# A change to a kernel

A Trainium2 kernel in Tile for eight cores. Each change is traced through the code before it is run; then its result is given, and at the end why.

## The inputs

From the reference program:

~~~python
kernel_name = 'mk_decoder_postln_d1_seqx_r8_4dee4f'
~~~

The reference program's inputs, by name, type and shape, before any split over the cores:

~~~text
x: bfloat16 [16, 56, 128]
ctx_768: bfloat16 [16, 1500, 96]
L0_attn_in_proj_w: bfloat16 [128, 288]
L0_attn_conv_w: bfloat16 [4, 1, 288]
L0_attn_conv_b: bfloat16 [288]
L0_attn_theta: bfloat16 [1, 1, 32, 4, 4]
L0_attn_decay_slopes: bfloat16 [28]
L0_attn_anchor_slopes: bfloat16 [4]
L0_attn_score_scale: bfloat16 [32]
L0_attn_deriv_logits: bfloat16 [3]
L0_attn_norm_scale: bfloat16 [32]
L0_attn_W_re: bfloat16 [16, 4]
L0_attn_W_im: bfloat16 [16, 4]
L0_attn_out_proj_w: bfloat16 [128, 128]
L0_xattn_Wq: bfloat16 [128, 128]
L0_xattn_bq: bfloat16 [128]
L0_xattn_Wk: bfloat16 [96, 128]
L0_xattn_bk: bfloat16 [128]
L0_xattn_Wv: bfloat16 [96, 128]
L0_xattn_bv: bfloat16 [128]
L0_ffn_Wr: bfloat16 [8, 128]
L0_ffn_br: bfloat16 [8]
L0_ffn_W1: bfloat16 [8, 512, 128]
L0_ffn_b1: bfloat16 [8, 512]
L0_ffn_W2: bfloat16 [8, 128, 512]
L0_ffn_b2: bfloat16 [8, 128]
L0_ffn_gamma: bfloat16 [128]
L0_ffn_beta: bfloat16 [128]
~~~

## The kernel

This version passes the check below.

~~~python
import math
import concourse.bass as bass
import concourse.tile as tile
from concourse import mybir
ACT = mybir.ActivationFunctionType
OP = mybir.AluOpType
AX = mybir.AxisListType
F32 = mybir.dt.float32
F16 = mybir.dt.float16
BF = mybir.dt.bfloat16
E = mybir.EngineType
U32 = mybir.dt.uint32
I32 = mybir.dt.int32
SHARD = ("core_a", "core_b", "hbm")
MAGIC = 12582912.0
TWO_PI = 6.283185
T = 128
def input_shard_spec():
    return {
        "x": (SHARD, None, None),
        "ctx_768": (SHARD, None, None),
        "L0_ffn_W1": (SHARD, None, None),
        "L0_ffn_b1": (SHARD, None),
        "L0_ffn_W2": (SHARD, None, None),
    }
def bcast(ap, parts):
    return ap.unsqueeze(0).broadcast_to([parts] + list(ap.shape))
def kernel(tc: tile.TileContext, ins: dict, outs: list) -> None:
    nc = tc.nc
    V, S, G, PE, SY = nc.vector, nc.scalar, nc.gpsimd, nc.tensor, nc.sync
    ins = {k: v[tuple(slice(None) for _ in v.shape)] for k, v in ins.items()}
    A = {k[8:]: v for k, v in ins.items() if k.startswith("L0_attn_")}
    X = {k[9:]: v for k, v in ins.items() if k.startswith("L0_xattn_")}
    Fn = {k[7:]: v for k, v in ins.items() if k.startswith("L0_ffn_")}
    x_in, ctx_in, out = ins["x"], ins["ctx_768"], outs[0][:, :, :]
    groups = [list(range(8))]
    with (
        tc.tile_pool(name="sb", bufs=1) as sb,
        tc.tile_pool(name="ps", bufs=4, space=bass.MemoryType.PSUM) as psf,
        tc.tile_pool(name="psb", bufs=3, space=bass.MemoryType.PSUM) as psb,
        tc.tile_pool(name="psw", bufs=1, space=bass.MemoryType.PSUM) as psw,
        tc.manual_schedule(engines={E.PE, E.Activation, E.DVE, E.SP}),
    ):
        def st(shape, dt, name):
            return sb.tile(shape, dt, name=name)
        def pt(shape, dt, name):
            return psf.tile(shape, dt, name=name, tag="f")
        def pb(shape, dt, name):
            return psb.tile(shape, dt, name=name, tag="b")
        cw = st([128, 4, 288], BF, "cw")
        SY.dma_start(out=cw[:], in_=bcast(A["conv_w"].rearrange("j o c -> j (o c)"), 128))
        w_in = st([128, 288], BF, "w_in")
        S.dma_start(out=w_in[:], in_=A["in_proj_w"])
        S.preload_act_table_set("natural_log_exp_and_others")
        x_bf = st([56, 2, 128], BF, "x_bf")
        SY.dma_start(out=x_bf[:], in_=x_in.rearrange("b l d -> l b d"))
        sl = st([T, 32], BF, "sl")
        SY.dma_start(out=sl[:, 0:28], in_=bcast(A["decay_slopes"], T))
        SY.dma_start(out=sl[:, 28:32], in_=bcast(A["anchor_slopes"], T))
        ssc = st([T, 32], BF, "ssc")
        SY.dma_start(out=ssc[:], in_=bcast(A["score_scale"], T))
        dl = st([T, 3], BF, "dl")
        SY.dma_start(out=dl[:], in_=bcast(A["deriv_logits"], T))
        th = st([T, 512], BF, "th")
        SY.dma_start(out=th[:], in_=bcast(A["theta"].flatten(), T))
        wq = st([128, 128], BF, "wq")
        SY.dma_start(out=wq[:], in_=X["Wq"])
        wk = st([96, 128], BF, "wk")
        SY.dma_start(out=wk[:], in_=X["Wk"])
        wo = st([128, 128], BF, "wo")
        SY.dma_start(out=wo[:], in_=A["out_proj_w"])
        w1 = st([128, 4, 128], BF, "w1")
        SY.dma_start(out=w1[:], in_=Fn["W1"].rearrange("e (p c) d -> p (e c) d", c=4))
        b1 = st([128, 4], BF, "b1")
        SY.dma_start(out=b1[:], in_=Fn["b1"].rearrange("e (p c) -> p (e c)", c=4))
        ctr = st([125, 2, 12, 96], BF, "ctr")
        SY.dma_start(out=ctr[:].rearrange("p b c d -> p b (c d)"), in_=ctx_in.rearrange("b (p c) d -> p b (c d)", c=12))
        w2 = st([128, 512], BF, "w2")
        SY.dma_start(out=w2[:], in_=Fn["W2"].rearrange("e d f -> d (e f)"))
        bq = st([128, 1], BF, "bq")
        SY.dma_start(out=bq[:], in_=X["bq"].unsqueeze(1))
        wv = st([96, 128], BF, "wv")
        SY.dma_start(out=wv[:], in_=X["Wv"])
        bvb = st([T, 128], BF, "bvb")
        SY.dma_start(out=bvb[:], in_=bcast(X["bv"], T))
        wr = st([8, 128], BF, "wr")
        SY.dma_start(out=wr[:], in_=Fn["Wr"])
        br = st([T, 8], BF, "br")
        SY.dma_start(out=br[:], in_=bcast(Fn["br"], T))
        b2 = st([8, 128], BF, "b2")
        SY.dma_start(out=b2[:], in_=Fn["b2"])
        gam = st([T, 128], BF, "gam")
        SY.dma_start(out=gam[:], in_=bcast(Fn["gamma"], T))
        bet = st([T, 128], BF, "bet")
        SY.dma_start(out=bet[:], in_=bcast(Fn["beta"], T))
        pool_order = tc.manual_schedule(engines={E.Pool})
        pool_order.__enter__()
        wz = st([128, 128], BF, "wz")
        V.memset(wz[:], 0.0)
        p_warm = psw.tile([128, 128], F32, name="p_warm")
        def warm(n):
            for _ in range(n):
                PE.matmul(p_warm[:], wz[:], wz[:], start=True, stop=True)
        idb = st([128, 128], BF, "idb")
        V.memset(idb[:], 1.0)
        G.affine_select(out=idb[:], in_=idb[:], pattern=[[1, 128]], compare_op=OP.is_equal,
                        fill=0.0, base=0, channel_multiplier=-1)
        par = st([T, 1], I32, "par")
        G.iota(par[:], pattern=[[0, 1]], base=0, channel_multiplier=1)
        cb = st([1, 288], BF, "cb")
        G.dma_start(out=cb[:], in_=A["conv_b"].unsqueeze(0))
        wri = st([4, 2, 16], BF, "wri")
        for r, k in enumerate(("W_re", "W_im")):
            G.dma_start(out=wri[:, r], in_=A[k].rearrange("(h m) o -> h (m o)", h=4))
        nsb = st([4, 2, 4], BF, "nsb")
        G.dma_start(out=nsb[:], in_=A["norm_scale"].rearrange("(r h m) -> h r m", r=2, h=4))
        xT = st([128, 131], BF, "xT")
        V.memset(xT[:], 0.0)
        ones = st([1, 128], BF, "ones")
        V.memset(ones[:], 1.0)
        epst = st([128, 1], F32, "epst")
        V.memset(epst[:], 1e-5)
        hpi = st([T, 1], F32, "hpi")
        V.memset(hpi[:], math.pi / 2)
        lnb = st([128, 1], F32, "lnb")
        V.memset(lnb[:], -10.0 * math.log(2.0))
        x2b = st([T, 128], BF, "x2b")
        V.memset(x2b[:, 127:128], 1.0)
        tri = st([T, T], BF, "tri")
        V.memset(tri[:], 1.0)
        blk = st([128, 32, 4], BF, "blk")
        V.memset(blk[:], 1.0)
        pos0 = st([T, 1], I32, "pos0")
        V.tensor_scalar(pos0[:], par[:], 63, None, OP.bitwise_and)
        npos = st([T, 32], F32, "npos")
        V.tensor_scalar(npos[:, 0:28], pos0[:].broadcast_to([T, 28]), 55.0, -55.0, OP.min, OP.add)
        V.tensor_scalar(npos[:, 28:32], pos0[:].broadcast_to([T, 4]), 55.0, -1.0, OP.min, OP.mult)
        sel = st([4, 32, 4], BF, "sel")
        V.tensor_scalar(sel[:], idb[0:4, 0:4].unsqueeze(1).broadcast_to([4, 32, 4]), -1.0, None, OP.mult)
        cen = st([128, 128], BF, "cen")
        V.tensor_scalar(cen[:], idb[:], -1.0 / 128, None, OP.add)
        idf = st([128, 128], F32, "idf")
        V.tensor_copy(idf[:], idb[:])
        G.affine_select(out=tri[:], in_=tri[:], pattern=[[1, T]], compare_op=OP.is_ge,
                        fill=0.0, base=0, channel_multiplier=-1)
        G.memset(tri[0:64, 64:128], 0.0)
        wjg = st([128, 4, 128], BF, "wjg")
        G.tensor_tensor(wjg[:], w_in[:, 128:256].unsqueeze(1).broadcast_to([128, 4, 128]), cw[:, :, 128:256], OP.mult)
        G.affine_select(out=blk[:], in_=blk[:], pattern=[[-4, 32], [0, 4]], compare_op=OP.is_ge,
                        fill=0.0, base=0, channel_multiplier=1)
        G.affine_select(out=blk[:], in_=blk[:], pattern=[[4, 32], [0, 4]], compare_op=OP.is_ge,
                        fill=0.0, base=3, channel_multiplier=-1)
        wns4 = st([4, 8, 4], BF, "wns4")
        G.tensor_tensor(wns4[:], wri[:].rearrange("p r (m o) -> p (r m) o", o=4),
                        nsb[:].rearrange("p r m -> p (r m)").unsqueeze(2).broadcast_to([4, 8, 4]), OP.mult)
        p_wn = pb([128, 32], F32, "p_wn")
        wns = st([128, 8, 4], BF, "wns")
        bd = st([128, 8, 32, 4], BF, "bd")
        wn_mm = lambda: PE.matmul(p_wn[:], sel[:].rearrange("p k h -> p (k h)"), wns4[:].rearrange("p r o -> p (r o)"), start=True, stop=True)
        wn_cp = lambda: V.tensor_copy(wns[:].rearrange("p r o -> p (r o)"), p_wn[:])
        def pool_bd(r):
            G.tensor_tensor(bd[:, 4 * r:4 * r + 4], blk[:].unsqueeze(1).broadcast_to([128, 4, 32, 4]),
                            wns[:, 4 * r:4 * r + 4].unsqueeze(2).broadcast_to([128, 4, 32, 4]), OP.mult)
        w1m = st([128, 4, 128], BF, "w1m")
        def make_w1m():
            G.tensor_tensor(w1m[:, :, 0:127], w1[:, :, 0:127], w1[:, :, 127:128].broadcast_to([128, 4, 127]), OP.subtract)
            G.tensor_copy(w1m[:, :, 127], b1[:])
        bqx = st([128, 128], BF, "bqx")
        iot = st([T, 8], F32, "iot")
        warm(20)
        p_xT = pt([128, 2, 64], BF, "p_xT")
        for b in range(2):
            PE.transpose(p_xT[:, b, 0:56], x_bf[:, b], idb[0:56, 0:56])
        wjx = st([128, 4, 128], BF, "wjx")
        wjs = st([128, 4, 32], BF, "wjs")
        V.tensor_tensor(wjs[:], w_in[:, 256:288].unsqueeze(1).broadcast_to([128, 4, 32]), cw[:, :, 256:288], OP.mult)
        V.tensor_tensor(wjx[:], w_in[:, 0:128].unsqueeze(1).broadcast_to([128, 4, 128]), cw[:, :, 0:128], OP.mult)
        V.tensor_copy(xT[:, 3:131].rearrange("d (b l) -> d b l", b=2)[:, :, 0:56], p_xT[:, :, 0:56])
        xTv = xT[:, 3:131]
        na = st([T, 32], F32, "na")
        V.scalar_tensor_tensor(na[:], sl[:], -1.0, sl[:], OP.mult, OP.min)
        p_sr = pb([T, 32], F32, "p_sr")
        p_x = pt([T, 128], F32, "p_x")
        p_g = pt([128, T], F32, "p_g")
        warm(4)
        for j in range(4):
            PE.matmul(p_sr[:], xT[:, j:j + T], wjs[:, j], start=j == 0, stop=False)
        PE.matmul(p_sr[:], ones[:], cb[:, 256:288], start=False, stop=True)
        PE.matmul(p_x[:], ones[:], cb[:, 0:128], start=True, stop=False)
        for j in range(4):
            PE.matmul(p_x[:], xT[:, j:j + T], wjx[:, j], start=False, stop=j == 3)
        xv = p_x[:]
        warm(6)
        spe = st([T, 32], F32, "spe")
        S.activation(spe[:], na[:], ACT.Exp)
        spl = st([T, 32], F32, "spl")
        S.activation(spl[:], spe[:], ACT.Ln, bias=1.0)
        dmx = st([T, 1], F32, "dmx")
        V.tensor_reduce(dmx[:], dl[:], AX.X, OP.max, negate=True)
        s1 = st([T, 32], F32, "s1")
        V.tensor_tensor(s1[:], p_sr[:], ssc[:], OP.mult)
        sp = st([T, 32], F32, "sp")
        V.scalar_tensor_tensor(sp[:], sl[:], 0.0, spl[:], OP.max, OP.add)
        s2 = st([T, 32], F32, "s2")
        V.tensor_scalar(s2[:], s1[:], 20.0, -20.0, OP.min, OP.max)
        dec = st([T, 32], F32, "dec")
        V.tensor_tensor(dec[:], sp[:], npos[:], OP.mult)
        arg = st([T, 32], F32, "arg")
        V.tensor_tensor(arg[:], dec[:], s2[:], OP.add)
        de = st([T, 3], F32, "de")
        dsum = st([T, 1], F32, "dsum")
        S.activation(de[:], dl[:], ACT.Exp, bias=dmx[:], accum_out=dsum[:])
        pwx = st([T, 32, 4], BF, "pwx")
        S.activation(pwx[:], arg[:].unsqueeze(2).broadcast_to([T, 32, 4]), ACT.Exp)
        S.preload_act_table_set("silu_and_others")
        ph = st([T, 4, 128], F32, "ph")
        rr = st([T, 4, 128], F32, "rr")
        uu = st([T, 4, 128], F16, "uu")
        ua = st([T, 4, 128], F16, "ua")
        sc = st([T, 2, 2, 2, 128], BF, "sc")
        rem = st([T, 2, 4, 128], BF, "rem")
        thv = th[:].rearrange("t (k m) -> t m k", m=4)
        hsl = [slice(0, 2), slice(2, 4)]
        i16 = mybir.dt.int16
        for hs in hsl:
            V.scalar_tensor_tensor(ph[:, hs], xv.unsqueeze(1).broadcast_to([T, 2, 128]), 1.0 / (2 * math.pi), thv[:, hs], OP.mult, OP.mult)
        for hs in hsl:
            V.tensor_scalar(rr[:, hs], ph[:, hs], MAGIC, MAGIC, OP.add, OP.subtract)
        pl = st([T, 128], F32, "pl")
        pl2 = st([T, 128], F32, "pl2")
        pp = st([T, 128], BF, "pp")
        V.tensor_tensor(uu[:, 0:2], ph[:, 0:2], rr[:, 0:2], OP.subtract)
        V.tensor_scalar(pl[:], xv, de[:, 2:3], de[:, 1:2], OP.mult, OP.subtract)
        V.tensor_scalar(ua[:, 0:2].bitcast(i16), uu[:, 0:2].bitcast(i16), 0x7FFF, None, OP.bitwise_and)
        V.tensor_tensor(uu[:, 2:4], ph[:, 2:4], rr[:, 2:4], OP.subtract)
        V.tensor_tensor(pl2[:], pl[:], xv, OP.mult)
        V.tensor_scalar(ua[:, 2:4].bitcast(i16), uu[:, 2:4].bitcast(i16), 0x7FFF, None, OP.bitwise_and)
        for h, hs in enumerate(hsl):
            S.activation(sc[:, h, 1], uu[:, hs], ACT.Sin, scale=TWO_PI)
            S.activation(sc[:, h, 0], ua[:, hs], ACT.Sin, scale=-TWO_PI, bias=hpi[:])
        scl = 1.0 / math.sqrt(128.0)
        p_den = pt([128, T], F32, "p_den")
        PE.matmul(p_den[:], pwx[:].rearrange("t k h -> t (k h)"), tri[:], start=True, stop=True)
        warm(3)
        for j in range(4):
            PE.matmul(p_g[:], wjg[:, j], xT[:, j:j + T], start=j == 0, stop=False)
        PE.matmul(p_g[:], cb[:, 128:256], ones[:], start=False, stop=True)
        ctxT = st([96, 3, 2, 4, 125], BF, "ctxT")
        def ctx_tr(i):
            p = pb([96, 2, 4, 128], BF, f"p_t{i}")
            for b in range(2):
                for c in range(4):
                    PE.transpose(p[:, b, c, 0:125], ctr[:, b, 4 * i + c], idb[0:125, 0:125])
            return p
        p_w3 = pb([128, 3, 128], F32, "p_w3")
        PE.matmul(p_w3[:, 0], wq[:], cen[:], start=True, stop=True)
        PE.matmul(p_w3[:, 1], wo[:], idb[:], start=True, stop=True)
        PE.matmul(p_w3[:, 2, 0:96], wk[:], idb[0:96, 0:96], start=True, stop=True)
        wn_mm()
        warm(11)
        wn_cp()
        V.scalar_tensor_tensor(pp[:], pl2[:], de[:, 0:1], pwx[:].rearrange("t k h -> t (k h)"), OP.subtract, OP.mult)
        pool_bd(0)
        pool_bd(1)
        G.tensor_copy(bqx[:], bq[:].broadcast_to([128, 128]))
        make_w1m()
        wrc = st([8, 128], F32, "wrc")
        wrm = st([8, 2], F32, "wrm")
        wrT = st([128, 8], F32, "wrT")
        G.iota(iot[:], pattern=[[1, 8]], base=0, channel_multiplier=0, allow_small_or_imprecise_dtypes=True)
        pool_order.__exit__(None, None, None)
        gt = st([128, T], F32, "gt")
        S.activation(gt[:], p_g[:], ACT.Silu)
        w3 = st([128, 3, 128], BF, "w3")
        wqT, woT, wkT = w3[:, 0], w3[:, 1], w3[:, 2, 0:96]
        S.copy(w3[:].rearrange("p a b -> p (a b)")[:, 0:352], p_w3[:].rearrange("p a b -> p (a b)")[:, 0:352])
        S.preload_act_table_set("natural_log_exp_and_others")
        for h in range(2):
            V.tensor_tensor(rem[:, h], sc[:, h].rearrange("t r m k -> t (r m) k"), pp[:].unsqueeze(1).broadcast_to([T, 4, 128]), OP.mult)
        dn = st([128, T], F32, "dn")
        V.tensor_scalar(dn[:], p_den[:], 1e-4, dsum[:], OP.max, OP.mult)
        dn3 = st([128, T], F32, "dn3")
        num = st([128, 2, 4, T], BF, "num")
        sq = st([128, 2, 4, T], BF, "sq")
        p_n = []
        for h in range(2):
            p = pt([128, 4, T], F32, f"p_n{h}")
            for m in range(4):
                PE.matmul(p[:, m], rem[:, h, m], tri[:], start=True, stop=True)
            p_n.append(p)
        p_a = pb([128, 96], F32, "p_a")
        PE.matmul(p_a[:], wqT, wkT, start=True, stop=True)
        wa = st([128, 96], BF, "wa")
        p_t0 = ctx_tr(0)
        V.tensor_copy(num[:, 0], p_n[0][:])
        S.activation(sq[:, 1], p_n[1][:], ACT.Square)
        V.scalar_tensor_tensor(dn3[:], dn[:], 32e-5, dn[:], OP.mult, OP.mult)
        V.tensor_tensor(sq[:, 0], num[:, 0], num[:, 0], OP.mult)
        V.tensor_copy(num[:, 1], p_n[1][:])
        S.copy(wa[:], p_a[:])
        warm(6)
        p_y = pt([128, T], F32, "p_y")
        p_ms = pt([128, T], F32, "p_ms")
        blkf = blk[:].rearrange("p k o -> p (k o)")
        order = [(h, r, m) for h in range(2) for r in range(2) for m in range(2)]
        def y_mm(h):
            for n, (r, m) in enumerate([(0, 0), (0, 1), (1, 0), (1, 1)]):
                PE.matmul(p_y[:], bd[:, 4 * r + 2 * h + m].rearrange("p k o -> p (k o)"), num[:, h, 2 * r + m],
                          start=h == 0 and n == 0, stop=h == 1 and n == 3)
        PE.matmul(p_ms[:], idf[:], dn3[:], start=True, stop=False)
        for n in range(4):
            PE.matmul(p_ms[:], blkf, sq[:, 0, n], start=False, stop=False)
        for n in range(4):
            PE.matmul(p_ms[:], blkf, sq[:, 1, n], start=False, stop=n == 3)
        y_mm(0)
        y_mm(1)
        p_b = pb([128, 2, 96], F32, "p_b")
        PE.matmul(p_b[:, 0], woT, wa[:], start=True, stop=True)
        PE.matmul(p_b[:, 1], bqx[:], wkT, start=True, stop=True)
        V.tensor_copy(ctxT[:, 0], p_t0[:, :, :, 0:125])
        V.tensor_reduce(wrm[:, 0:1], wr[:], AX.X, OP.add)
        V.tensor_scalar(wrm[:, 1:2], wrm[:, 0:1], -1.0 / 128, None, OP.mult)
        V.tensor_scalar(wrc[:], wr[:], wrm[:, 1:2], None, OP.add)
        wsh = st([128, 8, 128], BF, "wsh")
        wall = st([128, 8, 8, 128], BF, "wall")
        cwo = st([128, 2, 96], BF, "cwo")
        lv = st([128, T], F32, "lv")
        S.activation(lv[:], p_ms[:], ACT.Ln, scale=2.0 ** -25)
        gr = st([128, T], F32, "gr")
        S.activation(gr[:], lv[:], ACT.Exp, scale=-0.5, bias=lnb[:])
        S.copy(cwo[:], p_b[:])
        yg0 = st([128, T], F32, "yg0")
        V.tensor_tensor(yg0[:], p_y[:], gt[:], OP.mult)
        yg = st([128, T], BF, "yg")
        V.tensor_tensor(yg[:], yg0[:], gr[:], OP.mult)
        p_o = pt([T, 128], F32, "p_o")
        PE.matmul(p_o[:], xTv, idb[:], start=True, stop=False)
        p_q = pt([96, T], F32, "p_q")
        PE.matmul(p_q[:], wa[:], xTv, start=True, stop=False)
        p_t1 = ctx_tr(1)
        PE.matmul(p_o[:], yg[:], wo[:], start=False, stop=True)
        PE.matmul(p_q[:], cwo[:, 0], yg[:], start=False, stop=False)
        p_t2 = ctx_tr(2)
        cnt = [0]
        def stats(src):
            i = cnt[0] = cnt[0] + 1
            bs = st([T, 6], F32, f"bs{i}")
            V.bn_stats(bs[:], src)
            mv = st([T, 2], F32, f"mv{i}")
            V.bn_aggr(mv[:], bs[:])
            l = st([T, 1], F32, f"ll{i}")
            S.activation(l[:], mv[:, 1:2], ACT.Ln, bias=epst[:])
            return mv, l
        def rstd(l):
            rs = st([T, 1], F32, f"rs{cnt[0]}")
            S.activation(rs[:], l[:], ACT.Exp, scale=-0.5)
            return rs
        mv1, l1 = stats(p_o[:])
        p_wr = pb([128, 8], F32, "p_wr")
        PE.transpose(p_wr[:], wrc[:], idf[0:8, 0:8])
        V.tensor_copy(ctxT[:, 1], p_t1[:, :, :, 0:125])
        sd1 = st([T, 1], F32, "sd1")
        S.activation(sd1[:], l1[:], ACT.Exp, scale=0.5)
        rs1 = rstd(l1)
        p_w = pb([128, 8, 128], BF, "p_w")
        zc = st([T, 96], BF, "zc")
        V.tensor_scalar(zc[:], cwo[:, 1], sd1[:], None, OP.mult)
        PE.matmul(p_q[:], zc[:], idb[:], start=False, stop=True)
        for c in range(4):
            PE.transpose(p_w[:, c], w1m[:, c], idb[:])
            PE.transpose(p_w[:, 4 + c], w2[:, c::4], idb[:])
        S.copy(ctxT[:, 2], p_t2[:, :, :, 0:125])
        qk = st([96, T], BF, "qk")
        V.tensor_scalar(qk[:], p_q[:], scl, None, OP.mult)
        V.tensor_copy(wrT[:], p_wr[:])
        S.copy(wsh[:], p_w[:])
        with tc.collective(replica_groups=groups, shared_outs=[wall[:]], sems=1) as cc:
            (recv,) = cc.sems
            inc = cc.remote_dma_broadcast_einops(wall[:].rearrange("p e c f -> p e (c f)"), wsh[:].rearrange("p c f -> p (c f)"),
                                                 remote_sem=recv, repeat="R p f -> S p R f")
            cc.wait_inc(recv, inc, acquire=[wall[:]])
        nm = st([T, 3], F32, "nm")
        nb = st([T, 3], F32, "nb")
        ssum = st([T, 3], F32, "ssum")
        ex = st([T, 12, 125], BF, "ex")
        exT = st([125, 12, T], BF, "exT")
        octT = st([96, 3, T], BF, "octT")
        x1 = st([T, 128], F32, "x1")
        x1v = st([T, 128], F32, "x1v")
        p_O = []
        p_s = []
        def scores(i):
            p = pt([T, 500], F32, f"p_s{i}")
            for b in range(2):
                PE.matmul(p[64 * b:64 * b + 64], qk[:, 64 * b:64 * b + 64], ctxT[:, i, b].rearrange("d c p -> d (c p)"), start=True, stop=True)
            p_s.append(p)
        def smax(i):
            V.tensor_reduce(nm[:, i:i + 1], p_s[i][:], AX.X, OP.max, negate=True)
            if i == 0:
                V.tensor_tensor(nb[:, 0:1], nm[:, 0:1], rs1[:], OP.mult)
            else:
                V.scalar_tensor_tensor(nb[:, i:i + 1], nm[:, i:i + 1], rs1[:], nb[:, i - 1:i], OP.mult, OP.min)
        def sexp(i):
            S.activation(ex[:, 4 * i:4 * i + 4].rearrange("q c p -> q (c p)"), p_s[i][:], ACT.Exp, bias=nb[:, i:i + 1],
                         scale=rs1[:], accum_out=ssum[:, i:i + 1])
        p_e = []
        def extr(i):
            p = pb([125, 4, T], BF, f"p_e{i}")
            for c in range(4):
                PE.transpose(p[:, c], ex[:, 4 * i + c], idb[:])
            p_e.append(p)
        p_oc = []
        def pctx(i):
            p = pt([96, T], F32, f"p_oc{i}")
            for b in range(2):
                for c in range(4):
                    PE.matmul(p[:, 64 * b:64 * b + 64], ctr[:, b, 4 * i + c], exT[:, 4 * i + c, 64 * b:64 * b + 64], start=c == 0, stop=c == 3)
            p_oc.append(p)
        def pv(i):
            p = pt([T, 128], F32, f"p_O{i}")
            PE.matmul(p[:], octT[:, i], wv[:], start=True, stop=True)
            p_O.append(p)
        V.tensor_scalar(x1[:], p_o[:], mv1[:, 0:1], rs1[:], OP.subtract, OP.mult)
        V.tensor_tensor(x1v[:], x1[:], bvb[:], OP.add)
        scores(0)
        scores(1)
        scores(2)
        warm(10)
        smax(0)
        sexp(0)
        smax(1)
        sexp(1)
        smax(2)
        sexp(2)
        extr(0)
        warm(6)
        V.tensor_copy(exT[:, 0:4], p_e[0][:])
        extr(1)
        warm(2)
        V.tensor_copy(exT[:, 4:8], p_e[1][:])
        ff = st([T, 2], F32, "ff")
        S.activation(ff[:], nb[:, 0:2], ACT.Exp, scale=-1.0, bias=nb[:, 2:3])
        pctx(0)
        warm(3)
        extr(2)
        S.copy(octT[:, 0], p_oc[0][:])
        pctx(1)
        sa = st([T, 3], F32, "sa")
        V.scalar_tensor_tensor(sa[:, 0:1], ssum[:, 0:1], ff[:, 0:1], ssum[:, 2:3], OP.mult, OP.add)
        V.scalar_tensor_tensor(sa[:, 1:2], ssum[:, 1:2], ff[:, 1:2], sa[:, 0:1], OP.mult, OP.add)
        V.tensor_copy(exT[:, 8:12], p_e[2][:])
        S.copy(octT[:, 1], p_oc[1][:])
        V.reciprocal(sa[:, 2:3], sa[:, 1:2])
        fr = st([T, 2], F32, "fr")
        V.tensor_scalar(fr[:], ff[:], sa[:, 2:3], None, OP.mult)
        pv(0)
        pctx(2)
        pv(1)
        S.copy(octT[:, 2], p_oc[2][:])
        a0 = st([T, 128], F32, "a0")
        V.scalar_tensor_tensor(a0[:], p_O[0][:], fr[:, 0:1], x1v[:], OP.mult, OP.add)
        a1 = st([T, 128], F32, "a1")
        V.scalar_tensor_tensor(a1[:], p_O[1][:], fr[:, 1:2], a0[:], OP.mult, OP.add)
        warm(3)
        pv(2)
        r2 = st([T, 128], F32, "r2")
        V.scalar_tensor_tensor(r2[:], p_O[2][:], sa[:, 2:3], a1[:], OP.mult, OP.add)
        mv2, l2 = stats(r2[:])
        p_r2 = pb([128, T], F32, "p_r2")
        PE.transpose(p_r2[:], r2[:], idf[:])
        warm(9)
        r2T = st([128, T], F32, "r2T")
        V.tensor_copy(r2T[:], p_r2[:])
        rs2 = rstd(l2)
        p_lg = pb([T, 8], F32, "p_lg")
        PE.matmul(p_lg[:], r2T[:], wrT[:], start=True, stop=True)
        V.tensor_scalar(x2b[:, 0:127], r2[:, 0:127], mv2[:, 0:1], rs2[:], OP.subtract, OP.mult)
        x2 = st([T, 128], F32, "x2")
        warm(8)
        p_x2b = pt([128, T], BF, "p_x2b")
        PE.transpose(p_x2b[:], x2b[:], idb[:])
        x2T = st([128, T], BF, "x2T")
        S.copy(x2T[:], p_x2b[:])
        hT = st([128, 8, 4, T], BF, "hT")
        p_h = [None] * 8
        def first(e):
            p_h[e] = pt([128, 4, T], F32, f"p_h{e}")
            for c in range(4):
                PE.matmul(p_h[e][:, c], wall[:, e, c], x2T[:], start=True, stop=True)
        def relu(e, eng):
            if eng is S:
                S.activation(hT[:, e], p_h[e][:], ACT.Relu)
            else:
                V.tensor_scalar(hT[:, e], p_h[e][:], 0.0, None, OP.max)
        p_oe = [None] * 8
        def second(e):
            p_oe[e] = pb([T, 128], F32, f"p_oe{e}")
            for c in range(4):
                PE.matmul(p_oe[e][:], hT[:, e, c], wall[:, e, 4 + c], start=c == 0, stop=c == 3)
        x2 = st([T, 128], F32, "x2")
        xbt = st([T, 128], F32, "xbt")
        lg = st([T, 8], F32, "lg")
        V.scalar_tensor_tensor(lg[:], p_lg[:], rs2[:], br[:], OP.mult, OP.add)
        mx = st([T, 8], F32, "mx")
        V.max(mx[:], lg[:])
        nm1 = st([T, 1], F32, "nm1")
        V.tensor_scalar(nm1[:], mx[:, 0:1], -1.0, None, OP.mult)
        ix = st([T, 8], U32, "ix")
        V.max_index(ix[:], mx[:], lg[:])
        ew = st([T, 1], F32, "ew")
        S.activation(ew[:], mx[:, 1:2], ACT.Exp, bias=nm1[:])
        V.tensor_scalar(x2[:], r2[:], mv2[:, 0:1], rs2[:], OP.subtract, OP.mult)
        G.tensor_tensor(xbt[:], x2[:], bet[:], OP.add)
        ixf = st([T, 2], F32, "ixf")
        V.tensor_copy(ixf[:], ix[:, 0:2])
        ra = st([T, 8], F32, "ra")
        rb = st([T, 8], F32, "rb")
        rw = st([T, 8], F32, "rw")
        rwb = st([T, 8], BF, "rwb")
        ew1 = st([T, 1], F32, "ew1")
        V.tensor_scalar(ew1[:], ew[:], 1.0, None, OP.add)
        V.tensor_scalar(ra[:], iot[:], ixf[:, 0:1], None, OP.is_equal)
        tw1 = st([T, 1], F32, "tw1")
        V.reciprocal(tw1[:], ew1[:])
        V.tensor_scalar(rb[:], iot[:], ixf[:, 1:2], ew[:], OP.is_equal, OP.mult)
        rab = st([T, 8], F32, "rab")
        V.tensor_tensor(rab[:], ra[:], rb[:], OP.add)
        V.tensor_scalar(rwb[:], rab[:], tw1[:], None, OP.mult)
        V.tensor_scalar(rw[:], rab[:], tw1[:], None, OP.mult)
        first(0)
        first(1)
        relu(0, S)
        first(2)
        relu(1, S)
        first(3)
        second(0)
        relu(2, V)
        relu(3, S)
        acc = [None, None]
        def combine(e):
            old, nacc = acc[e % 2], st([T, 128], F32, f"acc{e}")
            V.scalar_tensor_tensor(nacc[:], p_oe[e][:], rw[:, e:e + 1], old[:], OP.mult, OP.add)
            acc[e % 2] = nacc
        acc[0] = x2
        first(4)
        combine(0)
        p_rT = pb([8, T], BF, "p_rT")
        PE.transpose(p_rT[:], rwb[:], idb[:])
        second(1)
        rT = st([8, T], BF, "rT")
        S.copy(rT[:], p_rT[:])
        relu(4, S)
        first(5)
        second(2)
        p_b2 = pt([T, 128], F32, "p_b2")
        PE.matmul(p_b2[:], rT[:], b2[:], start=True, stop=True)
        acc[1] = st([T, 128], F32, "accb")
        V.tensor_copy(acc[1][:], p_b2[:])
        relu(5, V)
        combine(1)
        first(6)
        relu(6, S)
        second(3)
        combine(2)
        first(7)
        relu(7, S)
        combine(3)
        second(4)
        combine(4)
        second(5)
        combine(5)
        second(6)
        combine(6)
        second(7)
        accs = st([T, 128], F32, "accs")
        V.tensor_tensor(accs[:], acc[0][:], acc[1][:], OP.add)
        acc[1] = accs
        combine(7)
        acc = acc[1]
        mv3, l3 = stats(acc[:])
        rs3 = rstd(l3)
        y4 = st([T, 128], F32, "y4")
        V.scalar_tensor_tensor(y4[:], acc[:], mv3[:, 0:1], gam[:], OP.subtract, OP.mult)
        y5 = st([T, 128], F32, "y5")
        V.scalar_tensor_tensor(y5[:], y4[:], rs3[:], xbt[:], OP.mult, OP.add)
        mv4, l4 = stats(y5[:])
        rs4 = rstd(l4)
        mine = st([T, 128], BF, "mine")
        V.tensor_scalar(mine[:], y5[:], mv4[:, 0:1], rs4[:], OP.subtract, OP.mult)
        every = st([T, 8, 128], BF, "every")
        with tc.collective(replica_groups=groups, shared_outs=[every[:]], sems=1) as cc:
            (recv,) = cc.sems
            inc = cc.remote_dma_broadcast_einops(every[:], mine[:], remote_sem=recv, repeat="R p f -> S p R f")
            cc.wait_inc(recv, inc, acquire=[every[:]])
        for b in range(2):
            (SY, S)[b].dma_start(out=out.rearrange("(r b) l d -> b l r d", b=2)[b], in_=every[64 * b:64 * b + 56])
~~~

## The check

Each version is built for the chip and then run in the instruction-level simulator with its race detector on. The run must end, and the outputs must be finite and agree with the reference within bounds. A version can fail by a data race, a semaphore race, a deadlock, NaN or inf, wrong values, a read of memory that it has not written, or a refusal by the build. The simulator fills memory that was never written with NaN and refuses most reads of bytes that still belong to an earlier tile. Tile gives a tile its slot at its first write; tiles of one tag take their slots in the order in which the code first writes them, while other ready work may be reordered; a deadlock over slots is found when the kernel is built.

## Change 1, to the kernel above

~~~diff
--- before.py
+++ after.py
@@ -268,6 +268,8 @@
         wrm = st([8, 2], F32, "wrm")
         wrT = st([128, 8], F32, "wrT")
         G.iota(iot[:], pattern=[[1, 8]], base=0, channel_multiplier=0, allow_small_or_imprecise_dtypes=True)
+        G.tensor_scalar(wrm[:, 1:2], wrm[:, 0:1], -1.0 / 128, None, OP.mult)
+        G.tensor_scalar(wrc[:], wr[:], wrm[:, 1:2], None, OP.add)
         pool_order.__exit__(None, None, None)
         gt = st([128, T], F32, "gt")
         S.activation(gt[:], p_g[:], ACT.Silu)
@@ -298,6 +300,8 @@
         V.tensor_tensor(sq[:, 0], num[:, 0], num[:, 0], OP.mult)
         V.tensor_copy(num[:, 1], p_n[1][:])
         S.copy(wa[:], p_a[:])
+        wrj = st([8, 128], F32, "wrj")
+        S.activation(wrj[:], wr[:], ACT.Copy, accum_out=wrm[:, 0:1])
         warm(6)
         p_y = pt([128, T], F32, "p_y")
         p_ms = pt([128, T], F32, "p_ms")
@@ -317,10 +321,6 @@
         p_b = pb([128, 2, 96], F32, "p_b")
         PE.matmul(p_b[:, 0], woT, wa[:], start=True, stop=True)
         PE.matmul(p_b[:, 1], bqx[:], wkT, start=True, stop=True)
-        V.tensor_copy(ctxT[:, 0], p_t0[:, :, :, 0:125])
-        V.tensor_reduce(wrm[:, 0:1], wr[:], AX.X, OP.add)
-        V.tensor_scalar(wrm[:, 1:2], wrm[:, 0:1], -1.0 / 128, None, OP.mult)
-        V.tensor_scalar(wrc[:], wr[:], wrm[:, 1:2], None, OP.add)
         wsh = st([128, 8, 128], BF, "wsh")
         wall = st([128, 8, 8, 128], BF, "wall")
         cwo = st([128, 2, 96], BF, "cwo")
@@ -329,6 +329,7 @@
         gr = st([128, T], F32, "gr")
         S.activation(gr[:], lv[:], ACT.Exp, scale=-0.5, bias=lnb[:])
         S.copy(cwo[:], p_b[:])
+        S.copy(ctxT[:, 0], p_t0[:, :, :, 0:125])
         yg0 = st([128, T], F32, "yg0")
         V.tensor_tensor(yg0[:], p_y[:], gt[:], OP.mult)
         yg = st([128, T], BF, "yg")
@@ -587,10 +588,11 @@
         rs4 = rstd(l4)
         mine = st([T, 128], BF, "mine")
         V.tensor_scalar(mine[:], y5[:], mv4[:, 0:1], rs4[:], OP.subtract, OP.mult)
-        every = st([T, 8, 128], BF, "every")
+        every = st([64, 8, 2, 128], BF, "every")
         with tc.collective(replica_groups=groups, shared_outs=[every[:]], sems=1) as cc:
             (recv,) = cc.sems
-            inc = cc.remote_dma_broadcast_einops(every[:], mine[:], remote_sem=recv, repeat="R p f -> S p R f")
+            inc = cc.remote_dma_broadcast_einops(every[:], mine[:], remote_sem=recv, repeat="R (p q) f -> S p R q f", sizes={"q": 2})
             cc.wait_inc(recv, inc, acquire=[every[:]])
         for b in range(2):
-            (SY, S)[b].dma_start(out=out.rearrange("(r b) l d -> b l r d", b=2)[b], in_=every[64 * b:64 * b + 56])
+            (SY, S)[b].dma_start(out=out.rearrange("(r b) (l q) d -> b l r (q d)", b=2, q=2)[b],
+                                 in_=every[32 * b:32 * b + 28].rearrange("p r q d -> p r (q d)"))
~~~

### Trace

1. The hunks in order.
 - Pool section: two new `G.tensor_scalar` lines after the `iot` iota, touching `wrm[:, 0:1]`, `wrm[:, 1:2]`, `wr`, `wrc`.
 - ScalarE section: new tile `wrj` [8,128] F32 and `S.activation(wrj[:], wr[:], ACT.Copy, accum_out=wrm[:, 0:1])`.
 - VectorE section: four lines removed, namely the `ctxT[:, 0]` copy, the `tensor_reduce` into `wrm[:, 0:1]`, the scale into `wrm[:, 1:2]` and the add into `wrc`.
 - ScalarE again: `S.copy(ctxT[:, 0], p_t0...)` after the `cwo` copy; PSUM tag `b`.
 - Tail: `every` becomes [64, 8, 2, 128], the einops broadcast splits partitions with `q` = 2, and the output DMA's views change.

2. Producers of `wrm`, in the order in which the code is traced. `wrm = st([8, 2], F32, "wrm")` has a pool of `bufs=1` and no initialisation. The first line that touches it is now `G.tensor_scalar(wrm[:, 1:2], wrm[:, 0:1], -1.0 / 128, None, OP.mult)`. It writes column 1 and reads column 0. The next is `G.tensor_scalar(wrc[:], wr[:], wrm[:, 1:2], None, OP.add)`. The only writer of column 0 is `accum_out=wrm[:, 0:1]`, which stands about thirty lines further down, after `S.copy(wa[:], p_a[:])`.

3. Question: can anything write column 0 before the Pool line in trace order? The lines between the `st` call and the Pool read are the `wrT` allocation and `G.iota(iot[:], ...)`. Neither touches `wrm`. The old writer, `V.tensor_reduce(wrm[:, 0:1], wr[:], AX.X, OP.add)`, is removed, and it too stood later. So column 0 has no earlier write.

4. Question: can the scheduler place the ScalarE accumulation first at run time? Dependencies are taken from the access history as instructions are traced. The Pool read comes first, so the later ScalarE write of the same bytes is a write after a read: the ScalarE instruction must wait for the Pool read, not the other way round. The order enforced is therefore the wrong one on every schedule. The code shows that its author relies on call order elsewhere: `wn_mm`, `wn_cp`, `pool_bd` and `make_w1m` are defined early and called later, with `wn_cp()` before `pool_bd(0)`. The two new lines are not deferred in this way; they are executed where they stand.

5. Consequence by numbers. `wrm[0:8, 0]` is 8 fp32 values, one per partition, never written when Pool reads them. The simulator holds NaN there. If that read went through, `wrm[:, 1]` would become NaN × −1/128 = NaN and `wrc` would be `wr` + NaN in all 8×128 elements. `PE.transpose(p_wr[:], wrc[:], idf[0:8, 0:8])` would carry it to `wrT`, then to `p_lg`, `lg` and the router weights. The late accumulation into column 0 is then read by nobody. The first event is the read of unwritten bytes.

6. ScalarE line itself. `wr` is SBUF bf16, loaded by `SY.dma_start(out=wr[:], in_=Fn["wr"])` in the `Wr` form of that line, so the input exists. The Trainium skill's ScalarE pages say Copy-like fillers are in every table set and that the accumulator output sums along the free dimension, which matches the old reduce. `wrj` costs 512 bytes per partition. Legal, but too late.

7. Correction to step 6: the load reads `Fn["Wr"]`, written in one form only. The finding there is unchanged.

8. Pool legality. Both new Pool instructions use SBUF operands only, so the ban on GpSimd touching PSUM is not met. The second reads what the first wrote on partitions 0 to 7, all on core 0.

9. Moved `ctxT[:, 0]` copy. `p_t0` is in tag `b` with 3 slots. Around it the first writes are `p_w3`, `p_a`, `p_t0`, `p_b`, `p_t1`, `p_t2`. `p_b` follows the release of `p_w3`, read by the `w3` copy; `p_t1` takes the slot of `p_a`, released by `S.copy(wa[:], p_a[:])`; `p_t2` needs `p_b` released by the `cwo` copy or `p_t0` released by the moved copy. On the ScalarE queue that copy follows `lv`, `gr` and `cwo`. These need `p_ms` and `p_b`, whose matmuls precede `p_t2` on TensorE, and none needs `p_t2`. No cycle arises. The reader of `ctxT[:, 0]` is `scores(0)`, later still.

10. Tail arithmetic. Row t = 64b + l goes to p = t // 2, q = t % 2. For b = 0, l = 0: p 0, q 0. For l = 55: p 27, q 1. For b = 1, l = 55: t = 119, p = 59, q 1. `every[32 * b:32 * b + 28]` takes p 0–27 and 32–59, and the output view `(l q)` with q = 2 agrees, so the intended indices match. `every` grows from 2048 to 4096 bytes per partition.

11. Question: is the source view of `mine` sound? `(p q)` splits the SBUF partition axis, so a later dimension `q` steps one partition. The Trainium skill's DMA page warns that an SBUF-side pattern whose non-leading dimension steps partitions mis-addresses. Whether the einops helper issues separate transfers per `q`, or accepts or refuses such a view, is not visible in the printed lines, so this stays open as a second risk.

12. Weighing. The read of `wrm[:, 0:1]` ahead of its only writer is certain on every schedule and comes early in the kernel; the tail split is uncertain and comes last, though a build refusal there could be met sooner. The forecast is that the version fails by reading memory that was never written, with NaN in the router as the trace that it would leave.

Verdict before the run: it reads memory that it has not written, or goes out of bounds (chance of passing: 3 in 100).

### Result

The version read memory that it had not written, or went out of bounds.

~~~text
concourse.bass_interp.WorkerFailure: Worker process crashed during simulation: 1 (exit code 1), 2 (exit code 1), 3 (exit code 1), 4 (exit code 1), 5 (exit code 1), 6 (exit code 1), 7 (exit code 1), 8 (exit code 1)
Worker 1 raised RuntimeError: Attempt to read data for sbuf tensor wrm_345 (id: 79) accessed memory that's uninitialized
(The other workers' errors are in this exception's `raised`, and on stderr.)
~~~

## Trying a fix

Steps 2 to 4 found this fault. The message's `wrm_345` (id 79) is the tile `wrm`, and its first reader is the Pool line scaling `wrm[:, 0:1]`. A repair must put both Pool lines after the accumulation into column 0; moving them leaves the ScalarE queue unchanged.

~~~diff
--- before.py
+++ after.py
@@ -269,6 +269,4 @@
         wrT = st([128, 8], F32, "wrT")
         G.iota(iot[:], pattern=[[1, 8]], base=0, channel_multiplier=0, allow_small_or_imprecise_dtypes=True)
-        G.tensor_scalar(wrm[:, 1:2], wrm[:, 0:1], -1.0 / 128, None, OP.mult)
-        G.tensor_scalar(wrc[:], wr[:], wrm[:, 1:2], None, OP.add)
         pool_order.__exit__(None, None, None)
         gt = st([128, T], F32, "gt")
@@ -303,4 +301,6 @@
         wrj = st([8, 128], F32, "wrj")
         S.activation(wrj[:], wr[:], ACT.Copy, accum_out=wrm[:, 0:1])
+        G.tensor_scalar(wrm[:, 1:2], wrm[:, 0:1], -1.0 / 128, None, OP.mult)
+        G.tensor_scalar(wrc[:], wr[:], wrm[:, 1:2], None, OP.add)
         warm(6)
         p_y = pt([128, T], F32, "p_y")
~~~

Column 0 is written before Pool reads it, and `wrc` is complete before its transpose. The Pool lines now stand outside `pool_order`, as `xbt` does, and their data dependencies order them. No tile or slot is added. The first run reached simulation, so the build accepted the tail. Its partition-splitting view of `mine` has not been simulated and remains the main risk, through wrong values or a bad read. Chance of passing: 74 in 100.

The patched version passed the check.

The run confirms that both Pool lines work below the accumulation; the patched version was not run on a chip. The patch cures the fault. It gives up only the two lines' place inside `pool_order`; the engine moves and the tail split stay. Another place to mend would be the `wrj` activation, moved above the Pool lines and so ahead of the Silu on ScalarE. The tail hunk passed with the rest in the simulator; how the helper addresses the split of `mine` on a chip is not visible in the printed lines.

## Why change 1 failed

Tile derives dependencies from the accesses in the order traced, so a read takes as its producer only a write that stands above it in the code. The old VectorE lines kept that order: the `tensor_reduce` stood directly above the scale that read column 0. A chip would be harmed by the failing version: Pool would scale whatever bytes SBUF held, and the router logits would be wrong (not run).

The trace in hindsight. Steps 2 to 4 decided it and hold. Two steps hold false words. Step 6 quotes `SY.dma_start(out=wr[:], in_=Fn["wr"])`; the line has `Fn["Wr"]`, as step 7 concedes. Step 9 leaves `p_wn` out of its list: the printed first writes are `p_w3`, `p_wn`, `p_a`, `p_t0`, `p_b`, `p_t1`, `p_t2`. `p_t1` after `p_a` is as the step says, and its finding of no cycle stands. Step 11 left the unseen einops helper open; the patched version keeps that split and passed, so the check accepts it.

To carry over. When a computation moves to an earlier place in a Tile kernel, on the same engine or another, check that each operand's writer stands above the read in the code, since a writer traced later is ordered after it.
